# A change to a kernel

A Trainium2 kernel in raw Bass. Each change is traced through the code before it is run; then its result is given, and at the end why.

## The inputs

The reference program's inputs, by name, type and shape:

~~~text
x: float32 [32, 128, 512]
ctx_2048: float32 [32, 128, 512]
L0_attn_Wq: float32 [512, 512]
L0_attn_Wk: float32 [512, 512]
L0_attn_Wv: float32 [512, 512]
L0_attn_Wo: float32 [512, 512]
L0_xattn_gamma: float32 []
L0_ffn_w1: float32 [2048, 512]
L0_ffn_b1: float32 [2048]
L0_ffn_ln_g: float32 [2048]
L0_ffn_ln_b: float32 [2048]
L0_ffn_w2: float32 [512, 2048]
L0_ffn_b2: float32 [512]
~~~

## The kernel

This version passes the check below. Parts that the changes do not touch are left out, as marked.

~~~python
from contextlib import ExitStack
import concourse.bass as bass
import numpy as np
from concourse import mybir
F32 = mybir.dt.float32
F32R = mybir.dt.float32r
BF16 = mybir.dt.bfloat16
ALU = mybir.AluOpType
ACT = mybir.ActivationFunctionType
AX = mybir.AxisListType
P = 128
S = 128
D = 512
KC = D // P
NH = 16
DH = D // NH
HPC = P // DH
XH = 8
XD = S // XH
F = 2048
# ... lines 21 to 31 stand in the diff
def later(b):
    return not (isinstance(b, int) and b == 0)
def pipeline(eng, NB, depth, step, also=None):
# ... lines 35 to 42 left out
def self_attention(nc, NB, t_in, scratch):
    with ExitStack() as ctx:
        def sb(name, shape, dt=F32):
            return ctx.enter_context(nc.sbuf_tensor("a_" + name, shape, dt))
        def sem(name):
            return ctx.enter_context(nc.semaphore("a_" + name))
# ... lines 49 to 53 left out
        ident = sb("ident", [P, P])
# ... lines 55 to 71 left out
        smax = sb("smax", [P, NH])
        prob = sb("prob", [P, NH, P])
# ... lines 74 to 80 left out
        mv = sb("mv", [P, 2])
        vare = sb("vare", [P, 1])
# ... lines 83 to 93 stand in the diff
        const_ld = sem("const_ld")
        w_hi_done = sem("w_hi_done")
# ... lines 96 to 112 left out
        score_done = sem("score_done")
        smax_done = sem("smax_done")
        sub_done = sem("sub_done")
        exp_done = sem("exp_done")
# ... lines 117 to 119 left out
        av_done = sem("av_done")
# ... lines 121 to 130 left out
        x1_split = sem("x1_split")
        c_split = sem("c_split")
        pool_passed = sem("pool_passed")
        dve_passed = sem("dve_passed")
        CONSTS = 4 + HPC
        block = ctx.enter_context(nc.Block())
        @block.sync
        def _(sp):
            def load_weight(n, w):
                sp.dma_start(stage[n][:, :, :], t_in[w]).then_inc(w_ld[n], 16)
            def step(t, on):
                if on(0):
                    if later(t):
                        sp.wait_ge(xT_split, t)
                    sp.dma_start(xT[:, :], rows(t_in["xT"], t)).then_inc(xT_ld, 16)
# ... lines 146 to 171 stand in the diff
            for c, d in ((ident[:, :], t_in["ident"]), (ident_b[:, :], t_in["ident_b"]), (cos[:, :], t_in["cos"]),
                         (sin[:, :], t_in["sin"])):
                sp.dma_start(c, d).then_inc(const_ld, 16)
            for h in range(HPC):
                sp.dma_start(mask4[:, h, :], t_in["mask"]).then_inc(const_ld, 16)
# ... lines 177 to 186 left out
            sp.wait_ge(part_st, 16 * PARTS * NB)
            sp.wait_ge(cpart_st, 16 * PARTS * NB)
        @block.gpsimd
        def _(pool):
            pool.memset(neg_half[:, :], -0.5).then_inc(pool_const, 1)
            def copy(out, in_):
                pool.sem_inc(pool_passed, 1)
                return pool.tensor_scalar(out, in_, 1.0, 0.0, ALU.mult, ALU.add)
            def split_xT(b):
# ... lines 196 to 198 left out
                copy(xT_hi[:, :, :], xT[:, :].rearrange("p (c n) -> p c n", c=KC)).then_inc(xT_hi_done, 1)
                pool.wait_ge(xT_hi_done, b + 1)
                pool.tensor_tensor(xT_lo[:, :, :], xT[:, :].rearrange("p (c n) -> p c n", c=KC),
                                   xT_hi[:, :, :].bitcast(F32), ALU.subtract).then_inc(xT_split, 1)
            def rope_q(b):
# ... lines 204 to 209 left out
                for e in range(2):
                    pool.tensor_tensor(s3[:, :, e:DH:2], q3[:, :, 1 - e:DH:2],
                                       sin[:, e:DH:2].unsqueeze(1).broadcast_to([P, NH, DH // 2]),
                                       ALU.mult).then_inc(q_rope, 1)
                pool.tensor_tensor(r3, q3, cos[:, :].unsqueeze(1).broadcast_to([P, NH, DH]),
# ... lines 215 to 228 stand in the diff
                    pool.wait_ge(x1_done, b)
                pool.tensor_tensor(rstd[:, :], vare[:, :], neg_half[:, :], ALU.pow).then_inc(rstd_done, 1)
            def split_x1(b):
# ... lines 232 to 243 stand in the diff
                if on(1):
                    split_ctx(t - 1)
# ... lines 246 to 251 left out
            pool.wait_ge(const_ld, 16 * CONSTS)
            pipeline(pool, NB, 3, step)
        @block.scalar
        def _(act):
            for n in (1, 0, 2, 3):
                act.wait_ge(w_ld[n], 16)
                dst = w_hi[:, :, n * D:(n + 1) * D] if n < 3 else wo_hi[:, :, :]
                act.activation(dst, stage[n][:, :, :], ACT.Copy).then_inc(w_hi_done, 1)
            def query(b):
# ... lines 261 to 263 left out
                act.activation(q_raw[:, :], q_ps[:, :], ACT.Copy).then_inc(q_raw_done, 1)
            def values(b):
                act.wait_ge(proj_done, 3 * b + 3)
                if later(b):
                    act.wait_ge(av_done, 2 * b)
                else:
                    act.wait_ge(rden_done, 1)
                act.activation(v1[:, :, 0:DH], v_ps[:, :].rearrange("p (h d) -> p h d", h=NH),
                               ACT.Copy).then_inc(v_done, 1)
            def k_transposed(b):
                act.wait_ge(tr_done, 2 * b + 1)
                if later(b):
                    act.wait_ge(score_done, 4 * b)
                for j in range(HPC):
                    lo, hi = DH * j, DH * (j + 1)
                    last = act.activation(kT[lo:hi, :, j, :],
                                          k_ps[lo:hi, :].rearrange("p (c n) -> p c n", c=KC), ACT.Copy)
                last.then_inc(trT_done, 1)
            def q_transposed(b):
                act.wait_ge(tr_done, 2 * b + 2)
                if later(b):
                    act.wait_ge(score_done, 4 * b)
                act.activation(qT[:, :, :], q_ps[:, :].rearrange("p (c n) -> p c n", c=KC),
                               ACT.Copy).then_inc(trT_done, 1)
            def exponentials(b, g):
                act.wait_ge(sub_done, 4 * b + 2 * g + 2)
                act.activation(prob[:, 8 * g:8 * g + 8, :], prob[:, 8 * g:8 * g + 8, :], ACT.Exp,
                               scale=float(1.0 / np.sqrt(np.float32(DH)))).then_inc(exp_done, 1)
            def prob_transposed(b, g):
                act.wait_ge(pT_done, 4 * b + g + 1)
                if g == 0 and later(b):
                    act.wait_ge(av_done, 2 * b - 1)
                act.activation(probT[:, 4 * g:4 * g + 4, :], bank[g][:, :].rearrange("p (h n) -> p h n", h=4),
                               ACT.Copy).then_inc(pT_act, 1)
            def out_high(b):
# ... lines 299 to 301 left out
                act.activation(oT_hi[:, :, :], o_ps[:, :].rearrange("p (c n) -> p c n", c=KC),
                               ACT.Copy).then_inc(oT_hi_done, 1)
# ... lines 304 to 320 left out
        def _(dve):
            dve.memset(kT[:, :, :, :].rearrange("p c j n -> p (c j n)"), 0.0).then_inc(k_rope, 1)
            dve.memset(v1[:, :, :].rearrange("p h d -> p (h d)"), 1.0).then_inc(rden_done, 1)
            for done, n in enumerate((1, 0, 2, 3)):
# ... lines 325 to 327 left out
                dve.tensor_tensor(lo, stage[n][:, :, :], hi.bitcast(F32), ALU.subtract).then_inc(w_lo_done, 1)
            def rope_k(b):
# ... lines 330 to 335 left out
                for e in range(2):
                    dve.tensor_tensor(s3[:, :, e:DH:2], k3[:, :, 1 - e:DH:2],
                                      sin[:, e:DH:2].unsqueeze(1).broadcast_to([P, NH, DH // 2]),
                                      ALU.mult).then_inc(k_rope, 1)
                dve.tensor_tensor(c3, k3, cos[:, :].unsqueeze(1).broadcast_to([P, NH, DH]),
                                  ALU.mult).then_inc(k_rope, 1)
                dve.wait_ge(k_rope, 4 * b + 4)
                dve.tensor_tensor(k_rot[:, :], k_cos[:, :], k_sin[:, :], ALU.add).then_inc(k_rope, 1)
            def out_low(b):
                dve.wait_ge(oT_hi_done, b + 1)
                dve.tensor_tensor(oT_lo[:, :, :], o_ps[:, :].rearrange("p (c n) -> p c n", c=KC),
                                  oT_hi[:, :, :].bitcast(F32), ALU.subtract).then_inc(oT_lo_done, 1)
            def maxima(b, g):
                dve.wait_ge(score_done, 4 * b + g + 1)
                dve.tensor_reduce(smax[:, 4 * g:4 * g + 4], bank[g][:, :].rearrange("p (h n) -> p h n", h=4), AX.X,
                                  ALU.max).then_inc(smax_done, 1)
            def shift(b, g):
# ... lines 353 to 355 left out
                dve.tensor_tensor(prob[:, 4 * g:4 * g + 4, :], bank[g][:, :].rearrange("p (h n) -> p h n", h=4),
                                  smax[:, 4 * g:4 * g + 4].unsqueeze(2).broadcast_to([P, 4, P]),
                                  ALU.subtract).then_inc(sub_done, 1)
            def residual(b):
# ... lines 360 to 363 left out
                dve.tensor_tensor(x1_sum[:, :], v_ps[:, :], x[:, :], ALU.add).then_inc(sum_done, 1)
            def statistics(b):
# ... lines 366 to 368 left out
                dve.sem_inc(dve_passed, 1)
                dve.bn_aggr(mv[:, :], bn[:, :]).then_inc(stat_done, 1)
                dve.wait_ge(stat_done, 3 * b + 2)
                dve.tensor_scalar(vare[:, :], mv[:, 1:2], EPS, None, ALU.add).then_inc(stat_done, 1)
            def norm_x1(b):
# ... lines 374 to 380 stand in the diff
                dve.wait_ge(pT_done, 4 * b + g + 1)
                if g == 2 and later(b):
                    dve.wait_ge(av_done, 2 * b)
                dve.tensor_copy(probT[:, 4 * g:4 * g + 4, :],
                                bank[g][:, :].rearrange("p (h n) -> p h n", h=4)).then_inc(pT_dve, 1)
            def normalise(b, g):
                av = (o_ps, bank[0])[g]
                a3 = av[:, 0:8 * (DH + 1)].rearrange("p (h d) -> p h d", h=8)
                dve.wait_ge(av_done, 2 * b + 1 + g)
# ... lines 390 to 393 left out
                dve.tensor_tensor(o[:, 8 * g:8 * g + 8, :], a3[:, :, 0:DH],
                                  rden[:, 8 * g:8 * g + 8].unsqueeze(2).broadcast_to([P, 8, DH]),
                                  ALU.mult).then_inc(o_done, 1)
# ... lines 397 to 423 left out
            dve.wait_ge(const_ld, 16 * CONSTS)
            pipeline(dve, NB, 2, step)
        @block.tensor
        def _(pe):
# ... lines 428 to 434 left out
            def project(b, n):
# ... lines 436 to 447 left out
                cols = slice(n * D, (n + 1) * D)
                triple(ps[:, :], xT_hi, xT_lo, w_hi[:, :, cols], w_lo[:, :, cols]).then_inc(proj_done, 1)
            def transpose(b, src, dst, ready, at):
                pe.wait_ge(ready, at)
                for c in range(KC):
                    last = pe.transpose(dst[:, c * P:(c + 1) * P], src[:, c * P:(c + 1) * P], ident[:, :])
                last.then_inc(tr_done, 1)
            def scores(b, c):
# ... lines 456 to 466 left out
                pe.matmul(bank[c][:, :], ident_b[:, :], mask4[:, :, :].rearrange("p j n -> p (j n)"),
                          start=False, stop=True).then_inc(score_done, 1)
            def transpose_out(b):
                pe.wait_ge(o_done, 2 * b + 2)
                for c in range(KC):
                    last = pe.transpose(o_ps[:, c * P:(c + 1) * P],
                                        o[:, c * HPC:(c + 1) * HPC, :].rearrange("p h d -> p (h d)"), ident[:, :])
# ... lines 474 to 484 left out
            def transpose_prob(b, g):
                pe.wait_ge(exp_done, 2 * b + g // 2 + 1)
                for h in range(4 * g, 4 * g + 4):
                    last = pe.transpose(bank[g][:, (h % 4) * P:(h % 4 + 1) * P], prob[:, h, :], ident[:, :])
                last.then_inc(pT_done, 1)
            def attend(b, g):
# ... lines 491 to 501 left out
                last.then_inc(av_done, 1)
# ... lines 503 to 532 left out
                    transpose_prob(t - 1, 2)
            pe.wait_ge(const_ld, 16 * CONSTS)
# ... lines 535 to 573 stand in the diff
        cT_ld = sem("cT_ld")
        vT_done = sem("vT_done")
        score_done = sem("score_done")
        exp_done = sem("exp_done")
        max_score = sem("max_score")
        max_done = sem("max_done")
        mt_done = sem("mt_done")
        neg_done = sem("neg_done")
        part_done = sem("part_done")
        max_ld = [[sem(f"max_ld{p}{g}") for g in range(2)] for p in range(2)]
        av_done = sem("av_done")
        heads_done = sem("heads_done")
        heads_st = [sem(f"heads_st{g}") for g in range(2)]
        den_ld = sem("den_ld")
        rden_done = sem("rden_done")
        rden_st = sem("rden_st")
# ... lines 590 to 596 stand in the diff
        def before(s, p):
            return (s + p - 1, 1 - p)
# ... lines 599 to 603 left out
            pair(NB // 2 - 1, False, True)
        @block.sync
# ... lines 606 to 620 stand in the diff
                sp.wait_ge(heads_done, 2 * b + g + 1)
                sp.dma_start(scratch["heads"][bass.ds(b * (2 * P) + g * P, P), :], heads[g][:, :]).then_inc(
                    heads_st[g], 16)
            def load_den(b):
                for g in range(2):
                    sp.wait_ge(heads_st[g], 16 * b + 16)
                    src = scratch["heads"][bass.ds(b * (2 * P) + g * P, P), :].rearrange(
                        "(h r) q -> h r q", r=2 * XD)[:, XD, :]
                    sp.dma_start(den[64 * g:64 * (g + 1), :], src).then_inc(den_ld, 16)
# ... lines 630 to 641 stand in the diff
                sp.dma_start(ffn_stage[m][:, cols], t_in[("w1T", "w2T")[m]][:, cols]).then_inc(ffn_ld[m], 16)
            def step(s, p, first, last, load, weights=((), ())):
# ... lines 644 to 646 left out
                    load_cT(t + 1)
                if not first:
# ... lines 649 to 655 stand in the diff
                if not first:
# ... lines 657 to 663 stand in the diff
            def pair(s, first, last):
                weights = [((), ()), ((), ())]
# ... lines 666 to 676 left out
                sp.wait_ge(heads_st[g], 16 * NB)
            sp.wait_ge(rden_st, 16 * NB)
# ... lines 679 to 721 stand in the diff
                store_max(s, p, 1, first=first)
                if not last:
                    values(*after(s, p), first=first)
                    store_max(*after(s, p), 0)
            def pair(s, first, last):
                step(s, 0, first, False)
                step(s, 1, False, last)
            pairs(pool, pair)
# ... lines 730 to 776 stand in the diff
                dve.wait_ge(rden_done, 2 * b + 2)
                if not first:
                    dve.wait_ge(rden_st, 16 * b)
# ... lines 780 to 797 stand in the diff
                            dve.tensor_reduce(ffn_abs[:, m, c:c + 1], ffn_stage[m][:, c * F:(c + 1) * F], AX.X,
                                              ALU.add, apply_absolute_value=True).then_inc(ffn_sums, 1)
# ... lines 800 to 804 left out
            dve.wait_ge(ffn_sums, 2 * KC)
        @block.tensor
# ... lines 807 to 875 stand in the diff
        def sb(name, shape, dt=F32):
            return ctx.enter_context(nc.sbuf_tensor("c_" + name, shape, dt))
        def sem(name):
            return ctx.enter_context(nc.semaphore("c_" + name))
# ... lines 880 to 884 left out
        ones = sb("ones", [P, P])
# ... lines 886 to 894 left out
        x1 = sb("x1", [P, D])
# ... lines 896 to 942 left out
        h_ps = [ctx.enter_context(nc.psum_tensor(f"c_h{i}", [P, D], F32)) for i in range(N1)]
        xqT_ps = ctx.enter_context(nc.psum_tensor("c_xqT_ps", [P, 2 * D], BF16))
        hqT_ps = [ctx.enter_context(nc.psum_tensor(f"c_hqT_ps{i}", [P, 2 * D], BF16)) for i in range(2)]
        y_ps = ctx.enter_context(nc.psum_tensor("c_y_ps", [P, D], F32))
        const_ld = sem("const_ld")
# ... lines 948 to 1001 left out
        def _(sp):
# ... lines 1003 to 1008 left out
            def step(t, on):
                if on(0):
                    if later(t):
                        sp.wait_ge(x2_sum_done, t)
                    src = scratch["heads"][bass.ds(t * (2 * P), 2 * P), :].rearrange(
                        "(h r) q -> h r q", r=2 * XD)[:, 0:XD, :]
                    sp.dma_start(head[:, :], src).then_inc(up_ld, 16)
                    src = scratch["rden"][bass.ds(t * XH, XH), :].unsqueeze(1).broadcast_to([XH, XD, D])
# ... lines 1017 to 1034 left out
        def _(pool):
            pool.memset(neg_half[:, :], -0.5).then_inc(pool_const, 1)
            pool.memset(magic[:, :], ROUND).then_inc(pool_const, 1)
            def unshift(m, c):
                dst = (w1 if m == 0 else w2)[:, :, :].rearrange("p a b -> p (a b)")
# ... lines 1040 to 1108 left out
        def _(act):
            act.wait_ge(pool_const, 2)
            def scale(m, c):
                if c == 0:
                    act.wait_ge(w_red, 3 * m + 3)
                part = stage[m][:, c * F:(c + 1) * F]
                act.activation(part, part, ACT.Identity, bias=magic[:, 0:1],
                               scale=w_scale[:, m:m + 1]).then_inc(w_scaled, 1)
# ... lines 1117 to 1127 left out
            def normalise(b):
# ... lines 1129 to 1131 left out
                act.activation(h_norm[:, :], h_act[:, :], ACT.Identity, bias=mid_bias[:, 0:1],
                               scale=mid_rstd[:, 0:1]).then_inc(norm_done, 1)
# ... lines 1134 to 1138 left out
            def round_h(b):
# ... lines 1140 to 1142 left out
                act.activation(hq_f[:, :], h_ln[:, :], ACT.Identity, bias=magic[:, 0:1],
                               scale=dn_q[:, 0:1]).then_inc(hq_f_done, 1)
# ... lines 1145 to 1185 left out
        def _(dve):
# ... lines 1187 to 1193 left out
            def clip(m, c):
                part = stage[m][:, c * F:(c + 1) * F]
# ... lines 1196 to 1285 left out
            def quantise_x2(b):
# ... lines 1287 to 1291 left out
                dve.tensor_scalar(xq[:, :], xq_f[:, :], ROUND, 127.0, ALU.subtract, ALU.min).then_inc(xq_done, 1)
            def x2_norm(b):
# ... lines 1294 to 1297 left out
                dve.tensor_scalar(x2[:, :], x2_sum[:, :], up_mv[:, 0:1], up_rstd[:, 0:1], ALU.subtract,
                                  ALU.mult).then_inc(x2_done, 1)
            def final_norm(b):
# ... lines 1301 to 1303 left out
                dve.tensor_scalar(result[:, :], y_sum[:, :], dn_mv[:, 0:1], dn_rstd[:, 0:1], ALU.subtract,
                                  ALU.mult).then_inc(result_done, 1)
            def quantise_h(b):
# ... lines 1307 to 1309 left out
                dve.tensor_scalar(hq[:, :], hq_f[:, :], ROUND, 127.0, ALU.subtract, ALU.min).then_inc(hq_done, 1)
# ... lines 1311 to 1364 left out
        def _(pe):
            pe.wait_ge(const_ld, 16 * CONSTS)
            for m in range(2):
                pe.wait_ge(w_red, 3 * m + 1)
                pe.matmul(y_ps[:, m:m + 1], ones[:, :], w_sum[:, m:m + 1], start=True, stop=True).then_inc(w_tot, 1)
            def transpose_h(b, g):
# ... lines 1371 to 1373 left out
                for c in range(8):
                    at = (8 * g + c) * P
                    last = pe.transpose(hqT_ps[g][:, c * P:(c + 1) * P], hq[:, at:at + P], ident_b[:, :])
# ... lines 1377 to 1417 left out
def decoder_layer(nc, NB, t_in, out):
    def dram(name, shape, dt=F32):
# ... lines 1420 to 1427 stand in the diff
    self_attention(nc, NB, t_in, {"x1": x1, "x_part": x_part, "c_part": c_part})
    with ExitStack() as ctx:
        stage = [ctx.enter_context(nc.sbuf_tensor(f"stage{m}", [P, KC * F], F32)) for m in range(2)]
        w_abs = ctx.enter_context(nc.sbuf_tensor("w_abs", [P, 2, KC], F32))
        cross_attention(nc, NB, t_in, {"x_part": x_part, "c_part": c_part, "heads": heads, "rden": per_part},
                        stage, w_abs)
        feed_forward(nc, NB, t_in, {"heads": heads, "rden": rden, "x1": x1, "x2": x2}, stage, w_abs, out)
def tables():
# ... lines 1436 to 1440 left out
    return {
        "cos": np.repeat(cos, 2, axis=1).astype(np.float32),
        "sin": np.stack([-sin, sin], axis=-1).reshape(S, DH).astype(np.float32),
        "ident": np.eye(P, dtype=np.float32),
        "ident_b": bf16(np.eye(P)),
        "mask": bf16(np.where(np.tril(np.ones((P, P), bool)), 0.0, MASKED)),
        "ones": np.ones((P, P), np.float32),
    }
def kernel(**inputs):
# ... lines 1450 to 1452 left out
    x, ctx = a["x"], a["ctx_2048"]
    NB = x.shape[0]
# ... lines 1455 to 1458 left out
    arrays = {
        "x": np.ascontiguousarray(x).reshape(NB * P, D), "xT": features_first(x),
        "ctx": np.ascontiguousarray(ctx).reshape(NB * P, D), "ctxT": features_first(ctx),
# ... lines 1462 to 1477 left out
~~~

## The check

Each version is built for the chip and then run in the instruction-level simulator with its race detector on. The run must end, and the outputs must be finite and agree with the reference within bounds. A version can fail by a data race, a semaphore race, a deadlock, NaN or inf, wrong values, a read of memory that it has not written, or a refusal by the build. The simulator fills memory that was never written with NaN and refuses most reads of bytes that still belong to an earlier tile. The race detector takes semaphore waits and drains, with what follows from them, as order. Queue order serves between TensorE's matmuls and transposes, except in the row-tile case below; on another engine it does not order a compute instruction's write after an earlier compute instruction's read, whatever the distance. It also counts as data races, when nothing orders them, two engines on one PSUM bank and 32-partition quadrant, reads included; two matmuls from different row tiles of one tiling mode into one bank and quadrant; and two Pool instructions in which different Q7 cores both read or both write the same 16 partitions, the cores being counted from each operand's start partition. A wait on an engine's compute instruction covers its earlier compute instructions. Most reads of SBUF or PSUM bytes last written under another tensor's name are refused, padding included.

## Change 1, to the kernel above

~~~diff
--- before.py
+++ after.py
@@ -21,11 +21,12 @@
 FC = F // P
 EPS = 1e-5
 MASKED = -1e30
-PARTS = 3
-X_PARTS = ((0, 3), (48, 2), (80, 1))
-C_PARTS = (0, 0, 0, 1, 1, 2)
-STACK = XD * len(C_PARTS)
+PARTS = 2
+X_BANDS = ((0, 0, 1), (1, 0, 2))
+C_BANDS = ((0, 0, 2), (2, 0, 1))
+STACK = 3 * XD
 ROWS = STACK + PARTS
+HALF = P // 2
 ROUND = 12582912.0
 def rows(ap, b, n=P):
     return ap[bass.ds(b * n, n), :]
@@ -83,11 +84,9 @@
         neg_half = sb("neg_half", [P, 1])
         rstd = sb("rstd", [P, 1])
         x1 = sb("x1", [P, D])
-        x1_part = sb("x1_part", [P, PARTS, D], BF16)
-        x1_rest = sb("x1_rest", [P, D])
+        x1_part = sb("x1_part", [P, PARTS, D], F32R)
         c_in = sb("c_in", [P, D])
-        c_part = sb("c_part", [P, PARTS, D], BF16)
-        c_rest = sb("c_rest", [P, D])
+        c_part = sb("c_part", [P, PARTS, D], F32R)
         bank = [ctx.enter_context(nc.psum_tensor(f"a_bank{i}", [P, D], F32)) for i in range(8)]
         v_ps, q_ps, k_ps, o_ps = bank[4], bank[5], bank[6], bank[7]
         w_ld = [sem(f"w_ld{n}") for n in range(4)]
@@ -146,26 +145,26 @@
                 if on(1):
                     b = t - 1
                     if later(b):
-                        sp.wait_ge(c_split, 4 * b)
+                        sp.wait_ge(c_split, 2 * b)
                     sp.dma_start(c_in[:, :], rows(t_in["ctx"], b)).then_inc(c_ld, 16)
                 if on(2):
                     b = t - 2
                     if later(b):
                         sp.wait_ge(sum_done, b)
                     sp.dma_start(x[:, :], rows(t_in["x"], b)).then_inc(x_ld, 16)
-                    sp.wait_ge(c_split, 4 * b + 4)
+                    sp.wait_ge(c_split, 2 * b + 2)
                     for j in range(PARTS):
                         dst = scratch["c_part"][bass.ds(b * PARTS * P + j * P, P), :]
-                        sp.dma_start(dst.rearrange("(d h) q -> h d q", h=XH), c_part[:, j, :]).then_inc(
+                        sp.dma_start(dst.rearrange("(d h) q -> h d q", h=XH), c_part[:, j, :].bitcast(F32)).then_inc(
                             cpart_st, 16)
                 if on(3):
                     b = t - 3
                     sp.wait_ge(x1_done, b + 1)
                     sp.dma_start(rows(scratch["x1"], b), x1[:, :]).then_inc(x1_st, 16)
-                    sp.wait_ge(x1_split, 4 * b + 4)
+                    sp.wait_ge(x1_split, 2 * b + 2)
                     for j in range(PARTS):
                         dst = scratch["x_part"][bass.ds(b * PARTS * P + j * P, P), :]
-                        sp.dma_start(dst.rearrange("(d h) q -> h d q", h=XH), x1_part[:, j, :]).then_inc(
+                        sp.dma_start(dst.rearrange("(d h) q -> h d q", h=XH), x1_part[:, j, :].bitcast(F32)).then_inc(
                             part_st, 16)
             load_weight(1, "wkT")
             step(0, lambda k: k == 0)
@@ -215,14 +214,10 @@
                                    ALU.mult).then_inc(q_rope, 1)
                 pool.wait_ge(q_rope, 4 * b + 3)
                 pool.tensor_tensor(q_rot[:, :], q_rot[:, :], q_sin[:, :], ALU.add).then_inc(q_rope, 1)
-            def split3(src, part, rest, s, b):
+            def split2(src, part, s, b):
                 copy(part[:, 0, :], src).then_inc(s, 1)
-                pool.wait_ge(s, 4 * b + 1)
-                pool.tensor_tensor(rest, src, part[:, 0, :], ALU.subtract).then_inc(s, 1)
-                pool.wait_ge(s, 4 * b + 2)
-                copy(part[:, 1, :], rest).then_inc(s, 1)
-                pool.wait_ge(s, 4 * b + 3)
-                pool.tensor_tensor(part[:, 2, :], rest, part[:, 1, :], ALU.subtract).then_inc(s, 1)
+                pool.wait_ge(s, 2 * b + 1)
+                pool.tensor_tensor(part[:, 1, :], src, part[:, 0, :].bitcast(F32), ALU.subtract).then_inc(s, 1)
             def power(b):
                 pool.wait_ge(stat_done, 3 * b + 3)
                 if later(b):
@@ -232,12 +227,12 @@
                 pool.wait_ge(x1_done, b + 1)
                 if later(b):
                     pool.wait_ge(part_st, 16 * PARTS * b)
-                split3(x1[:, :], x1_part, x1_rest[:, :], x1_split, b)
+                split2(x1[:, :], x1_part, x1_split, b)
             def split_ctx(b):
                 pool.wait_ge(c_ld, 16 * b + 16)
                 if later(b):
                     pool.wait_ge(cpart_st, 16 * PARTS * b)
-                split3(c_in[:, :], c_part, c_rest[:, :], c_split, b)
+                split2(c_in[:, :], c_part, c_split, b)
             def step(t, on):
                 if on(0):
                     split_xT(t)
@@ -374,7 +369,7 @@
                 dve.wait_ge(rstd_done, b + 1)
                 if later(b):
                     dve.wait_ge(x1_st, 16 * b)
-                    dve.wait_ge(x1_split, 4 * b)
+                    dve.wait_ge(x1_split, 2 * b)
                 dve.tensor_scalar(x1[:, :], x1_sum[:, :], mv[:, 0:1], rstd[:, 0:1], ALU.subtract,
                                   ALU.mult).then_inc(x1_done, 1)
             def prob_transposed(b, g):
@@ -535,39 +530,35 @@
             pipeline(pe, NB, 2, step)
 def cross_attention(nc, NB, t_in, scratch, ffn_stage, ffn_abs):
     XG = XH // 2
+    PAIRS = XH * KC // 2
     UNITS = XH * KC
-    MT = 1
-    E_BANK = [u % 3 for u in range(UNITS)]
-    M_BANK = 2 * [0, 1, 2, 0, 2, 0, 2, 0, 1, 2, 0, 1, 2, 0, 1, 2]
-    M_BANK[16:20] = [0, 1, 2, 0]
-    def last_user(banks, u):
-        v = u - 1
-        while banks[v % UNITS] != banks[u]:
-            v -= 1
-        return v
+    STEPS = XH
+    def half(e, n=ROWS):
+        return slice(HALF * e, HALF * e + n)
+    def bank_of(k):
+        return k % 3
     with ExitStack() as ctx:
         def sb(name, shape, dt=F32):
             return ctx.enter_context(nc.sbuf_tensor("b_" + name, shape, dt))
         def sem(name):
             return ctx.enter_context(nc.semaphore("b_" + name))
-        xs = [[sb(f"xs{p}{g}", [ROWS, XG, D], BF16) for g in range(2)] for p in range(2)]
-        cs = [[sb(f"cs{p}{g}", [ROWS, XG, D], BF16) for g in range(2)] for p in range(2)]
+        xs = [[sb(f"xs{p}{g}", [P, 2, D], F32R) for g in range(2)] for p in range(2)]
+        cs = [[sb(f"cs{p}{g}", [P, 2, D], F32R) for g in range(2)] for p in range(2)]
         ident = sb("ident", [P, P])
         cT_in = sb("cT_in", [P, KC, S])
         vT = [sb(f"vT{p}", [P, KC, XH, 2 * XD]) for p in range(2)]
         prob = [sb(f"prob{i}", [P, D]) for i in range(8)]
-        smax = [sb(f"smax{g}", [P, XG * KC]) for g in range(2)]
+        smax = [sb(f"smax{g}", [P, 2, 2, KC]) for g in range(2)]
         neg_max = [sb(f"neg_max{g}", [XG * KC, P]) for g in range(2)]
-        max_part = [sb(f"max_part{g}", [XG * KC, PARTS, P], BF16) for g in range(2)]
-        max_rest = [sb(f"max_rest{g}", [XG * KC, P]) for g in range(2)]
+        max_part = [sb(f"max_part{g}", [XG * KC, PARTS, P], F32R) for g in range(2)]
         heads = [sb(f"heads{g}", [P, D]) for g in range(2)]
         den = sb("den", [P, XH * D // P])
         rcp = sb("rcp", [P, XH * D // P])
         gamma = sb("gamma", [P, 1])
         rden = sb("rden", [P, XH * D // P])
+        m_ps = [ctx.enter_context(nc.psum_tensor(f"b_m{i}", [P, 2, D], F32)) for i in range(2)]
         e_ps = [ctx.enter_context(nc.psum_tensor(f"b_e{i}", [P, D], F32)) for i in range(3)]
-        m_ps = [ctx.enter_context(nc.psum_tensor(f"b_m{i}", [P, D], F32)) for i in range(3)]
-        av_ps = [ctx.enter_context(nc.psum_tensor(f"b_av{g}", [P, D], F32)) for g in range(2)]
+        av_ps = ctx.enter_context(nc.psum_tensor("b_av", [P, D], F32))
         const_ld = sem("const_ld")
         ones_done = sem("ones_done")
         stack_ld = [[sem(f"stack_ld{p}{g}") for g in range(2)] for p in range(2)]
@@ -590,7 +581,8 @@
         pool_passed = sem("pool_passed")
         ffn_ld = [sem(f"ffn_ld{m}") for m in range(2)]
         ffn_sums = sem("ffn_sums")
-        STACK_LOADS = len(X_PARTS) + len(C_PARTS)
+        STACK_LOADS = 2 * (len(X_BANDS) + len(C_BANDS))
+        MAX_LOADS = 2 * PARTS
         block = ctx.enter_context(nc.Block())
         def after(s, p):
             return s + p, 1 - p
@@ -606,15 +598,19 @@
         def _(sp):
             def load_stacks(s, p, g):
                 b = 2 * s + p
-                def part_rows(src, first, n):
-                    return src[bass.ds(b * (PARTS * P) + first * P, n * P), :].rearrange(
-                        "(r h) q -> r h q", h=XH)[:, g * XG:(g + 1) * XG, :]
-                for at, n in X_PARTS:
-                    sp.dma_start(xs[p][g][at:at + n * XD, :, :], part_rows(scratch["x_part"], 0, n)).then_inc(
-                        stack_ld[p][g], 16)
-                for band, part in enumerate(C_PARTS):
-                    sp.dma_start(cs[p][g][band * XD:(band + 1) * XD, :, :],
-                                 part_rows(scratch["c_part"], part, 1)).then_inc(stack_ld[p][g], 16)
+                def part_rows(src, e, part, n):
+                    rows_of = src[bass.ds(b * (PARTS * P) + part * P, n * P), :].rearrange(
+                        "(r h) q -> r h q", h=XH)
+                    return rows_of[:, XG * g + 2 * e:XG * g + 2 * e + 2, :]
+                for e in range(2):
+                    for band, part, n in X_BANDS:
+                        at = HALF * e + XD * band
+                        sp.dma_start(xs[p][g][at:at + n * XD, :, :].bitcast(F32),
+                                     part_rows(scratch["x_part"], e, part, n)).then_inc(stack_ld[p][g], 16)
+                    for band, part, n in C_BANDS:
+                        at = HALF * e + XD * band
+                        sp.dma_start(cs[p][g][at:at + n * XD, :, :].bitcast(F32),
+                                     part_rows(scratch["c_part"], e, part, n)).then_inc(stack_ld[p][g], 16)
             def load_cT(b):
                 sp.dma_start(cT_in[:, :, :].rearrange("p c n -> p (c n)"), rows(t_in["ctxT"], b)).then_inc(cT_ld, 16)
             def store_heads(b, g):
@@ -630,12 +626,15 @@
             def store_rden(b):
                 sp.wait_ge(rden_done, 2 * b + 3)
                 sp.dma_start(scratch["rden"][bass.ds(b * P, P), :], rden[:, :]).then_inc(rden_st, 16)
+            sp.wait_ge(ones_done, 2)
             load_stacks(0, 0, 0)
             sp.dma_start(ident[:, :], t_in["ident"]).then_inc(const_ld, 16)
             sp.dma_start(gamma[:, :], t_in["gamma"].partition_broadcast(P)).then_inc(const_ld, 16)
+            sp.wait_ge(ones_done, 4)
             load_stacks(0, 0, 1)
             load_cT(0)
             for g in range(2):
+                sp.wait_ge(ones_done, 6 + 2 * g)
                 load_stacks(0, 1, g)
             def load_weights(m, c):
                 cols = slice(c * F, (c + 1) * F)
@@ -649,7 +648,7 @@
                     store_heads(t - 1, 1)
                     load_den(t - 1)
                 if load:
-                    sp.wait_ge(score_done, UNITS * t + UNITS // 2)
+                    sp.wait_ge(score_done, PAIRS * t + PAIRS // 2)
                     load_stacks(s + 1, p, 0)
                 for m, c in weights[0]:
                     load_weights(m, c)
@@ -657,7 +656,7 @@
                     store_rden(t - 1)
                 store_heads(t, 0)
                 if load:
-                    sp.wait_ge(score_done, UNITS * t + UNITS)
+                    sp.wait_ge(score_done, PAIRS * t + PAIRS)
                     load_stacks(s + 1, p, 1)
                 for m, c in weights[1]:
                     load_weights(m, c)
@@ -679,43 +678,42 @@
         @block.gpsimd
         def _(pool):
             n = 0
-            for ones in (*(c[STACK:ROWS, :, :].rearrange("r h q -> r (h q)") for half in cs for c in half),
-                         *(v[:, :, :, XD:2 * XD] for v in vT)):
-                pool.memset(ones, 1.0).then_inc(ones_done, 1)
+            for c in (cs[0][0], cs[0][1], cs[1][0], cs[1][1]):
+                for e in range(2):
+                    pool.memset(c[HALF * e + 32:HALF * (e + 1), :, :].bitcast(F32), 1.0).then_inc(ones_done, 1)
+                    n += 1
+                    pool.wait_ge(ones_done, n)
+            for v in vT:
+                pool.memset(v[:, :, :, XD:2 * XD], 1.0).then_inc(ones_done, 1)
                 n += 1
                 pool.wait_ge(ones_done, n)
             def values(s, p, first=False):
                 b = 2 * s + p
                 pool.wait_ge(cT_ld, 16 * b + 16)
                 if not first:
-                    pool.wait_ge(av_done, XH * (b - 1))
+                    pool.wait_ge(av_done, STEPS * (b - 1))
                 pool.sem_inc(pool_passed, 1)
                 pool.tensor_scalar(vT[p][:, :, :, 0:XD], cT_in[:, :, :].rearrange("p c (h d) -> p c h d", h=XH),
                                    1.0, 0.0, ALU.mult, ALU.add).then_inc(vT_done, 1)
             def store_max(s, p, g, first=False):
-                at = 8 * (2 * s + p) + 4 * g
+                at = 4 * (2 * s + p) + 2 * g
                 pool.wait_ge(neg_done, 2 * (2 * s + p) + g + 1)
                 if not first:
                     s_before, p_before = before(s, p)
-                    pool.wait_ge(max_ld[p_before][g], 16 * PARTS * s_before + 16 * PARTS)
+                    pool.wait_ge(max_ld[p_before][g], 16 * MAX_LOADS * s_before + 16 * MAX_LOADS)
                 pool.sem_inc(pool_passed, 1)
                 pool.tensor_scalar(max_part[g][:, 0, :], neg_max[g][:, :], 1.0, 0.0, ALU.mult, ALU.add).then_inc(
                     part_done, 1)
                 pool.wait_ge(part_done, at + 1)
-                pool.tensor_tensor(max_rest[g][:, :], neg_max[g][:, :], max_part[g][:, 0, :], ALU.subtract).then_inc(
-                    part_done, 1)
+                pool.tensor_tensor(max_part[g][:, 1, :], neg_max[g][:, :], max_part[g][:, 0, :].bitcast(F32),
+                                   ALU.subtract).then_inc(part_done, 1)
                 pool.wait_ge(part_done, at + 2)
                 pool.sem_inc(pool_passed, 1)
-                pool.tensor_scalar(max_part[g][:, 1, :], max_rest[g][:, :], 1.0, 0.0, ALU.mult, ALU.add).then_inc(
-                    part_done, 1)
-                pool.wait_ge(part_done, at + 3)
-                pool.tensor_tensor(max_part[g][:, 2, :], max_rest[g][:, :], max_part[g][:, 1, :],
-                                   ALU.subtract).then_inc(part_done, 1)
-                pool.wait_ge(part_done, at + 4)
-                pool.sem_inc(pool_passed, 1)
-                for j in range(PARTS):
-                    pool.dma_start(xs[p][g][STACK + j:STACK + j + 1, :, :].rearrange("r h q -> r (h q)"),
-                                   max_part[g][:, j, :]).then_inc(max_ld[p][g], 16)
+                for e in range(2):
+                    for j in range(PARTS):
+                        row = HALF * e + STACK + j
+                        pool.dma_start(xs[p][g][row:row + 1, :, :].rearrange("r h q -> r (h q)").bitcast(F32),
+                                       max_part[g][2 * KC * e:2 * KC * (e + 1), j, :].bitcast(F32)).then_inc(max_ld[p][g], 16)
             values(0, 0, first=True)
             store_max(0, 0, 0, first=True)
             def step(s, p, first, last):
@@ -730,47 +728,47 @@
         @block.scalar
         def _(act):
             def copy_heads(b, g, first=False):
-                act.wait_ge(av_done, XH * b + KC * (g + 1))
+                act.wait_ge(av_done, STEPS * b + KC * (g + 1))
                 if not first:
                     act.wait_ge(heads_st[g], 16 * b)
-                act.activation(heads[g][:, :], av_ps[g][:, :], ACT.Copy).then_inc(heads_done, 1)
-            def negate_max(b, g, first=False):
+                act.activation(heads[g][:, :], av_ps[:, :], ACT.Copy).then_inc(heads_done, 1)
+            def evict_max(b, g, first=False):
                 act.wait_ge(mt_done, 2 * b + g + 1)
                 if not first:
-                    act.wait_ge(part_done, 8 * b + 4 * g - 4)
-                act.activation(neg_max[g][:, :], m_ps[MT][0:XG * KC, 0:P], ACT.Copy, scale=-1.0).then_inc(
-                    neg_done, 1)
+                    act.wait_ge(part_done, 4 * b + 2 * g - 2)
+                act.activation(neg_max[g][:, :], m_ps[0][0:XG * KC, 0, 0:P], ACT.Copy).then_inc(neg_done, 1)
             def step(t, first, second=False, last=False):
-                for n in range(XH):
+                for n in range(STEPS):
                     for j in range(XG):
-                        u = XG * n + j
-                        act.wait_ge(score_done, UNITS * t + u + 1)
+                        k = XG * n + j
+                        if j % 2 == 0:
+                            act.wait_ge(score_done, PAIRS * t + k // 2 + 1)
                         if j == 0 and not (first and n < 2):
-                            act.wait_ge(av_done, XH * t + n - 1)
-                        act.activation(prob[u % 8][:, :], e_ps[E_BANK[u]][:, :], ACT.Exp, scale=0.25).then_inc(
+                            act.wait_ge(av_done, STEPS * t + n - 1)
+                        act.activation(prob[k % 8][:, :], e_ps[bank_of(k)][:, :], ACT.Exp, scale=0.25).then_inc(
                             exp_done, 1)
                     if n == 0:
-                        negate_max(t, 1, first=first)
+                        evict_max(t, 1, first=first)
                     if n == 4 and not last:
-                        negate_max(t + 1, 0)
-                    if n == 1 and not first:
+                        evict_max(t + 1, 0)
+                    if n == 0 and not first:
                         copy_heads(t - 1, 1, first=second)
-                    if n == 5:
+                    if n == 4:
                         copy_heads(t, 0, first=first)
             def pair(s, first, last):
                 step(2 * s, first)
                 step(2 * s + 1, False, second=first, last=last)
-            negate_max(0, 0, first=True)
+            evict_max(0, 0, first=True)
             pairs(act, pair)
             copy_heads(NB - 1, 1)
         @block.vector
         def _(dve):
-            def unit_max(b, u):
-                h, qc = divmod(u, KC)
-                at = (h % XG) * KC + qc
-                dve.wait_ge(max_score, UNITS * b + u + 1)
-                dve.tensor_reduce(smax[h // XG][:, at:at + 1], m_ps[M_BANK[u]][:, :], AX.X, ALU.max).then_inc(
-                    max_done, 1)
+            def pair_max(b, u):
+                slot, qc = divmod(u, KC)
+                g, j = divmod(slot, 2)
+                dve.wait_ge(max_score, PAIRS * b + u + 1)
+                dve.tensor_reduce(smax[g][:, :, j, qc], m_ps[u % 2][:, :, :], AX.X, ALU.max,
+                                  negate=True).then_inc(max_done, 1)
             def reciprocals(b, first=False):
                 dve.wait_ge(den_ld, 32 * b + 32)
                 dve.reciprocal(rcp[:, :], den[:, :]).then_inc(rden_done, 1)
@@ -780,18 +778,18 @@
                 dve.tensor_scalar(rden[:, :], rcp[:, :], gamma[:, 0:1], None, ALU.mult).then_inc(rden_done, 1)
             dve.memset(rcp[:, :], 0.0).then_inc(rden_done, 1)
             dve.wait_ge(rden_done, 1)
-            for u in range(UNITS):
-                unit_max(0, u)
+            for u in range(PAIRS):
+                pair_max(0, u)
             dve.wait_ge(const_ld, 32)
             def step(s, p, first, second, last):
                 t = 2 * s + p
-                for n in range(XH):
+                for n in range(STEPS):
                     if not last:
-                        for j in range(XG):
-                            unit_max(t + 1, XG * n + j)
+                        for j in range(2):
+                            pair_max(t + 1, 2 * n + j)
                     if n == 5 and not first:
                         reciprocals(t - 1, first=second)
-                    if last and n in (0, XH - 1):
+                    if last and n in (0, STEPS - 1):
                         m = min(n, 1)
                         dve.wait_ge(ffn_ld[m], 16 * KC)
                         for c in range(KC):
@@ -807,69 +805,77 @@
         def _(pe):
             def max_unit(s, p, u, first=False, after_mt=None):
                 b = 2 * s + p
-                h, qc = divmod(u, KC)
-                g, j = divmod(h, XG)
-                if u % (UNITS // 2) == 0:
+                slot, qc = divmod(u, KC)
+                g, j = divmod(slot, 2)
+                if u % (PAIRS // 2) == 0:
                     pe.wait_ge(stack_ld[p][g], 16 * STACK_LOADS * s + 16 * STACK_LOADS)
-                user = last_user(M_BANK, u)
-                if user >= 0 or not first:
-                    pe.wait_ge(max_done, UNITS * b + user + 1)
+                if not (first and u < 2):
+                    pe.wait_ge(max_done, PAIRS * b + u - 1)
                 if after_mt is not None:
                     pe.wait_ge(neg_done, after_mt)
-                pe.matmul(m_ps[M_BANK[u]][:, :], xs[p][g][0:STACK, j, qc * P:(qc + 1) * P], cs[p][g][0:STACK, j, :],
-                          start=True, stop=True).then_inc(max_score, 1)
-            def transpose_max(s, p, g, beside=None):
-                pe.wait_ge(max_done, UNITS * (2 * s + p) + UNITS // 2 * (g + 1))
-                if beside is not None:
-                    pe.wait_ge(max_done, beside)
-                pe.transpose(m_ps[MT][0:XG * KC, 0:P], smax[g][:, :], ident[:, :]).then_inc(mt_done, 1)
+                for e in range(2):
+                    last = pe.matmul(m_ps[u % 2][:, e, :], xs[p][g][half(e, STACK), j, qc * P:(qc + 1) * P],
+                                     cs[p][g][half(e, STACK), j, :], start=True, stop=True)
+                last.then_inc(max_score, 1)
+            def transpose_max(s, p, g, beside):
+                pe.wait_ge(max_done, beside)
+                pe.transpose(m_ps[0][0:XG * KC, 0, 0:P], smax[g][:, :, :, :].rearrange("p e b c -> p (e b c)"),
+                             ident[:, :]).then_inc(mt_done, 1)
             def products(s, p, n, first=False):
                 b = 2 * s + p
                 g, lc = divmod(n, KC)
                 pe.wait_ge(exp_done, UNITS * b + XG * n + XG)
                 if n == 0:
                     pe.wait_ge(vT_done, b + 1)
-                if lc == 0 and not first:
-                    pe.wait_ge(heads_done, 2 * b + g - 1)
-                for j in range(XG):
-                    last = pe.matmul(av_ps[g][2 * XD * j:2 * XD * (j + 1), :], vT[p][:, lc, XG * g + j, :],
-                                     prob[(XG * n + j) % 8][:, :], start=(lc == 0), stop=(lc == KC - 1))
+                if lc == 0 and not (first and g == 0):
+                    pe.wait_ge(heads_done, 2 * b + g)
+                for h in range(XG):
+                    e, j = divmod(h, 2)
+                    last = pe.matmul(av_ps[2 * XD * h:2 * XD * (h + 1), :], vT[p][:, lc, XG * g + h, :],
+                                     prob[(XG * n + 2 * j + e) % 8][:, :], start=(lc == 0), stop=(lc == KC - 1))
                 last.then_inc(av_done, 1)
+            def score_unit(s, p, u, first):
+                t = 2 * s + p
+                n, j = divmod(u, 2)
+                g, lc = divmod(n, KC)
+                if u % (PAIRS // 2) == 0:
+                    pe.wait_ge(max_ld[p][g], 16 * MAX_LOADS * s + 16 * MAX_LOADS)
+                if u >= 1:
+                    pe.wait_ge(exp_done, UNITS * t + 2 * u - 1)
+                elif not first:
+                    pe.wait_ge(exp_done, UNITS * t)
+                for e in range(2):
+                    last = pe.matmul(e_ps[bank_of(2 * u + e)][:, :], cs[p][g][half(e), j, lc * P:(lc + 1) * P],
+                                     xs[p][g][half(e), j, :], start=True, stop=True)
+                last.then_inc(score_done, 1)
             def step(s, p, first, second, last):
                 t = 2 * s + p
-                for n in range(XH):
-                    g, lc = divmod(n, KC)
-                    if lc == 0:
-                        pe.wait_ge(max_ld[p][g], 16 * PARTS * s + 16 * PARTS)
-                    for j in range(XG):
-                        u = XG * n + j
-                        user = last_user(E_BANK, u)
-                        if user >= 0 or not first:
-                            pe.wait_ge(exp_done, UNITS * t + user + 1)
-                        pe.matmul(e_ps[E_BANK[u]][:, :], cs[p][g][:, j, lc * P:(lc + 1) * P], xs[p][g][:, j, :],
-                                  start=True, stop=True).then_inc(score_done, 1)
+                for n in range(STEPS):
+                    for j in range(2):
+                        u = 2 * n + j
+                        score_unit(s, p, u, first)
                         if not last:
-                            after_mt = {8: 2 * t + 2, 24: 2 * t + 3}.get(u)
+                            after_mt = {2: 2 * t + 2, 10: 2 * t + 3}.get(u)
                             max_unit(*after(s, p), u, after_mt=after_mt)
                     if n == 0:
-                        transpose_max(s, p, 1, beside=None if last else UNITS * (t + 1) + 2)
+                        transpose_max(s, p, 1, PAIRS * (t + 1) + (0 if last else 1))
                     if n == 4 and not last:
-                        transpose_max(*after(s, p), 0, beside=UNITS * (t + 1) + 18)
+                        transpose_max(*after(s, p), 0, PAIRS * (t + 1) + 9)
                     if n:
                         products(s, p, n - 1, first=first)
                     elif not first:
-                        products(*before(s, p), XH - 1)
+                        products(*before(s, p), STEPS - 1)
             def pair(s, first, last):
                 step(s, 0, first, False, False)
                 step(s, 1, False, first, last)
-            for u in range(UNITS):
-                max_unit(0, 0, u, first=True, after_mt=1 if u == 24 else None)
-                if u == 19:
-                    pe.wait_ge(const_ld, 32)
-                    transpose_max(0, 0, 0, beside=18)
-            pe.wait_ge(ones_done, 6)
+            pe.wait_ge(ones_done, 10)
+            pe.wait_ge(const_ld, 32)
+            for u in range(PAIRS):
+                max_unit(0, 0, u, first=True, after_mt=1 if u == 10 else None)
+                if u == 9:
+                    transpose_max(0, 0, 0, 9)
             pairs(pe, pair)
-            products(NB // 2 - 1, 1, XH - 1)
+            products(NB // 2 - 1, 1, STEPS - 1)
 def feed_forward(nc, NB, t_in, scratch, stage, w_abs, out):
     N1 = F // D
     with ExitStack() as ctx:
@@ -1420,8 +1426,8 @@
         return nc.dram_tensor(name, shape, dt, kind="Internal").ap()
     x1 = dram("scratch_x1", [NB * P, D])
     x2 = dram("scratch_x2", [NB * P, D])
-    x_part = dram("scratch_x_part", [NB * PARTS * P, D], BF16)
-    c_part = dram("scratch_c_part", [NB * PARTS * P, D], BF16)
+    x_part = dram("scratch_x_part", [NB * PARTS * P, D])
+    c_part = dram("scratch_c_part", [NB * PARTS * P, D])
     heads = dram("scratch_heads", [NB * 2 * P, D])
     rden = dram("scratch_rden", [NB * XH, D])
     per_part = rden.rearrange("r (c q) -> (r c) q", q=XH * D // P)
~~~

### Trace

1. Hunks in order.
 - Constants: PARTS 3→2, X_BANDS/C_BANDS, STACK=48, ROWS=50, HALF=64.
 - Self-attention: x1_part and c_part become F32R [P,2,D], the rest buffers go; c_split and x1_split count 2 per batch; stores bitcast to F32; split3 becomes split2.
 - Cross-attention setup: xs/cs are [P,2,D] F32R with head pairs at partitions 0 and 64; smax is [P,2,2,KC]; PSUM is m_ps 2×2 banks, e_ps 3, av_ps 1.
 - SP: new bands, ones_done waits, score_done counted in pairs.
 - Pool: memsets from partition 32, store_max with two parts and four DMAs.
 - ACT: evict_max, moved copy_heads, bank_of.
 - DVE: pair_max with `negate=True`.
 - PE: paired matmuls, score_unit, new waits.
 - DRAM: x_part and c_part become F32.

2. Splits. `copy(part[:, 0, :], src)` gives count 2b+1, and the subtract gives 2b+2. SP waits `2 * b + 2`; reloads of c_in wait `2 * b`; norm_x1 waits `x1_split` 2b. Does the next batch's write of part[0] race the Pool subtract that read it? The `cpart_st`/`part_st` wait follows stores that themselves waited for 2b+2, so the subtract has finished. F32R read by the subtract through bitcast is the form of split_xT. Space falls: 4096 bytes against 3072+2048 per split.

3. Stack contents. XD=16. x bands: hi in rows 0:16, then hi and lo in 16:48. c bands: hi and lo in 0:32, hi in 32:48. Products are hi·hi, hi·lo, lo·hi, the usual two-part expansion. Rows 48, 49 of x take the two max parts against ones in c. Head slice `XG*g + 2*e` with index j gives local head 2e+j. Source and target are both n·16 × 2 × 512. All F32 transfers, so SP's no-cast rule holds through the bitcasts.

4. Ones. The memset covers c partitions 32:64 and 96:128, hence also rows 32:48 that a load must overwrite. Can the load land first? SP waits 2 before cs[0][0], 4 before cs[0][1], 6 and 8 before cs[1][0] and cs[1][1], and the memset list is in that order, with a Pool wait after each. The two vT memsets make 10, which PE awaits. Later loads leave rows 48 and 49 alone. Reads stop at row 49 of each half; row 48 and 49 of xs come from the max DMAs. No unwritten row is read.

5. Load counts. Per (p,g): 2 halves × (2+2) = 8 = STACK_LOADS. Max loads are 2×2 = 4 = MAX_LOADS. Reloading group 0 waits 16t+8 scores, group 1 waits 16t+16; max matmuls of t precede these on PE, and the Trainium skill's PSUM page says matmuls start and complete in program order.

6. Max pipeline. Pair u writes m_ps[u%2], its two row tiles in two different banks, so the PSUM page's warning against different row tiles in one bank is met. Wait is 16b+u−1: u=2 needs count 1 (pair 0); u=15 needs 14 (pair 13); next batch u=0 needs 16b−1 (pair 14). Right each time.
 The transpose uses m_ps[0] bank 0. First: after u=9 it waits 9, so pair 8 has been read; u=10 waits neg_done 1. In a step: after pairs 0 and 1 of t+1 it waits 16(t+1)+1, and u=2 waits 2t+2; after pair 9 it waits 16(t+1)+9, and u=10 waits 2t+3. In the last step it waits 16(t+1), all maxima of t. ACT's read is therefore alone in the bank.
 Does DVE overwrite smax[1] at pair 8 of t+1 under the transpose of t? Its max_score wait is on a PE matmul issued after that transpose, which a wait covers.

7. Order of maxima. smax [P,e,j,qc] flattens to 16 columns; the transpose gives rows e·8+j·4+qc. The DMA takes rows 8e:8e+8, 8×128 = 1024 values, into one row of 2×512 as (j, qc, q). That matches. The reduction reads two contiguous PSUM banks of 512 with one PSUM input and writes [P,2] in SBUF; `negate=True` replaces ACT's scale −1, taken as negating the result.

8. store_max. Per call two increments; at = 4b+2g agrees. evict_max waits 4b+2g−2, the end of the same g one batch earlier. Could the DMAs overwrite xs rows 48, 49 still read by scores of t−2? neg_done follows a transpose of t that PE issued after those scores, so the order is closed. max_part is reused only after max_ld of the batch before reaches 64 per round.

9. Scores. Pair u uses k=2u, 2u+1, banks k%3. Old users are 2u−3 and 2u−2, covered by exp count 2u−1: u=1 (banks 2, 0) waits 1; u=2 (banks 1, 2) waits 3; u=15 waits 29. At a new batch, 32 mod 3 = 2, but u=0 waits all 32t. A bank does change row tile between users (k and k+3 differ in parity); the exp wait, after ACT's read of the finished score, orders them.
 prob slot (4n+2j+e)%8 in products matches k=4n+2j+e, and head 2e+j matches vT. The slot's reuse waits av_done 8t+n−1, which is products n−2.

10. av_ps is now one bank: 4+3+1 = 8 banks. Products of group 1 wait heads_done 2b+1, group 0 waits 2b. Is there a cycle? At n=4 PE issues scores 8 and 9, the transpose and products 3 (count 8t+4). ACT does exps 16..19, evict_max, then copy_heads(t,0) on 8t+4, giving heads_done 2t+1; PE reaches products 4 only at n=5. PE's second score at n=5 needs exp 21, which ACT does after that copy. Closed. At n=0 of t, PE issues products 7 of t−1 after the transpose; ACT's copy of (t−1,1) waits 8t, and products 0 come at n=1 on heads_done 2t. SP's store of (t−1,1) supplies later heads_st. No cycle. The four products write quadrants 0, 32, 64, 96, each starting its own zero region.

11. Legality. Matmul operands are both F32R; K=48 or 50 starts at 0 or 64, the 64-row tiles. Memset starts 32 and 96 stand on quadrants. F32R stacks arrive by DMA as F32 bits already rounded when Pool wrote F32R, and 1.0 is exact; whether the builder demands a rounding producer directly is not shown. The pool_passed increments drop in number, and no printed line waits on them.

12. Weighing. No printed fault remains open. Dropping lo·lo leaves an error like the projections' `triple`, so values should hold. The riskiest access is the e_ps bank crossing row tiles, closed by `pe.wait_ge(exp_done, UNITS * t + 2 * u - 1)`. Residual doubt lies with the builder over F32R by DMA and with tolerance. The forecast is a pass.

Verdict before the run: it passes the check (chance of passing: 77 in 100).

### Result

The version passed the check. It also gave the right result on a Trainium2 chip.

## Why change 1 passed

A near version failed with a data race:

~~~text
RaceCondition: Single-core race (core 0)
WRITE(b_cs10) without proper synchronization with prior op WRITE(b_cs10) which is Pool instruction #363, but this WRITE is only synchronized with Pool instructions through #362. The current op is SDMA packets on HWDGE queue of SP (qSPDynamicHW) engines 0,1,2,3,4,5,6,7,8,9,10,11,12,13,14,15 (#290 on engine 0).
Prior Instruction I-1718 :  PL Memset wait:S[b_ones_done]>=4 out=[dt.float32@b_cs10_set+32768:[[1024, 32], [1, 1024]]] mode=Const constant=1065353216  update:S[b_ones_done]++1
[cut]
~~~

From that version to this one:

~~~diff
--- before.py
+++ after.py
@@ -627,11 +627,13 @@
                 sp.wait_ge(rden_done, 2 * b + 3)
                 sp.dma_start(scratch["rden"][bass.ds(b * P, P), :], rden[:, :]).then_inc(rden_st, 16)
-            sp.wait_ge(ones_done, 4)
+            sp.wait_ge(ones_done, 2)
             load_stacks(0, 0, 0)
             sp.dma_start(ident[:, :], t_in["ident"]).then_inc(const_ld, 16)
             sp.dma_start(gamma[:, :], t_in["gamma"].partition_broadcast(P)).then_inc(const_ld, 16)
+            sp.wait_ge(ones_done, 4)
             load_stacks(0, 0, 1)
             load_cT(0)
             for g in range(2):
+                sp.wait_ge(ones_done, 6 + 2 * g)
                 load_stacks(0, 1, g)
             def load_weights(m, c):
@@ -677,12 +679,7 @@
         def _(pool):
             n = 0
-            for e in range(2):
-                for g in range(2):
-                    pool.memset(cs[0][g][HALF * e + 32:HALF * (e + 1), :, :].bitcast(F32), 1.0).then_inc(ones_done, 1)
-                    n += 1
-                    pool.wait_ge(ones_done, n)
-            for e in range(2):
-                for g in range(2):
-                    pool.memset(cs[1][g][HALF * e + 32:HALF * (e + 1), :, :].bitcast(F32), 1.0).then_inc(ones_done, 1)
+            for c in (cs[0][0], cs[0][1], cs[1][0], cs[1][1]):
+                for e in range(2):
+                    pool.memset(c[HALF * e + 32:HALF * (e + 1), :, :].bitcast(F32), 1.0).then_inc(ones_done, 1)
                     n += 1
                     pool.wait_ge(ones_done, n)
~~~

The c stacks are written twice: Pool fills partitions 32:64 and 96:128 of each with ones, and the loads put the third band into rows 32:48 and 96:112. Here nothing orders the Pool write before the SP DMA write except a wait.

In this version the memset list goes tile by tile, two halves each, and `pool.wait_ge(ones_done, n)` follows every memset. So counts 2, 4, 6 and 8 mean that `cs[0][0]`, `cs[0][1]`, `cs[1][0]` and `cs[1][1]` are filled; SP waits for each before its load, the last two by `sp.wait_ge(ones_done, 6 + 2 * g)`.

The near version waited once, for 4, which covered the `cs[0]` tiles, and loaded `cs[1]` with no further wait. Its message names this pair: the SP write to `b_cs10` against Pool #363, a memset that itself waits for `b_ones_done` 4 and starts at 32768 = 32 × 1024, partition 32; the load was ordered only through #362.

With these counts the reorder is needed too: in the old order a count of 6 would leave the upper half of `cs[1][0]`, memset 7, open (not run). The rule is the check's, applied by the message: semaphore waits count as order. A late memset would replace the band with ones on a chip (not run).

The trace in hindsight. Step 4 decided it: it asked whether the load can land first and closed that with counts 2, 4, 6, 8 and 10, which recount correctly. Step 12 named the e_ps row tiles as riskiest, while the near version broke at step 4's place. Steps 7 and 11 left guesses, that `negate=True` negates the result and that the builder accepts F32R stacks filled by DMA; step 12 leaned on `triple`, whose body is left out, for accuracy. The pass and the right chip result settle the last two, the F32R stacks and the accuracy, for this version.

To carry over. When a memset that starts on a 32-partition boundary also covers rows a DMA fills, match each load's wait count to the order of the memsets, for every tile and both halves.
